# A change to a kernel

A Trainium2 kernel in Tile. Each change is traced through the code before it is run; then its result is given, and at the end why.

## The kernel

This version passes the check below.

~~~python
import math
from contextlib import ExitStack
import concourse.bass as bass
import concourse.tile as tile
from concourse import bass_isa, mybir
from concourse.masks import make_identity
from concourse._compat import with_exitstack
F32 = mybir.dt.float32
AF = mybir.ActivationFunctionType
ALU = mybir.AluOpType
AX = mybir.AxisListType
PSUM = bass.MemoryType.PSUM
DRAM = bass.MemoryType.DRAM
P = 128
TB = 512
NQ = TB // P
EPS_LN = 1e-5
EPS_SM = 1e-15
@with_exitstack
def two_cross_attentions(
    ctx: ExitStack,
    tc: tile.TileContext,
    x: bass.AP,
    xT: bass.AP,
    cT: bass.AP,
    maskT: bass.AP,
    wq0: bass.AP,
    bq0: bass.AP,
    wk0: bass.AP,
    bk0: bass.AP,
    wv0: bass.AP,
    bv0: bass.AP,
    wo0: bass.AP,
    bo0: bass.AP,
    g0: bass.AP,
    b0: bass.AP,
    g0c: bass.AP,
    b0c: bass.AP,
    wq1: bass.AP,
    wk1: bass.AP,
    wv1: bass.AP,
    wo1: bass.AP,
    bo1: bass.AP,
    g1: bass.AP,
    b1: bass.AP,
    out: bass.AP,
):
    nc = tc.nc
    B, S, D = x.shape
    K = maskT.shape[1]
    E = wq0.shape[1]
    H = 16
    DK = E // H
    HD = D // H
    assert K == P and DK == 64 and HD == 32
    ND = D // P
    NE = E // P
    NG = H // 4
    SPB = S // TB
    NB = B * SPB
    scaling = 1.0 / math.sqrt(HD)
    def where(t):
        return t // SPB, (t % SPB) * TB
    ctx.enter_context(tc.manual_schedule(engines={mybir.EngineType.PE}))
    const = ctx.enter_context(tc.tile_pool(name="const", bufs=1))
    dram = ctx.enter_context(tc.tile_pool(name="dram", bufs=1, space=DRAM))
    mpool = ctx.enter_context(tc.tile_pool(name="mpool", bufs=2))
    sp = ctx.enter_context(tc.tile_pool(name="sp", bufs=6))
    p_sc = ctx.enter_context(tc.tile_pool(name="p_sc", bufs=1, space=PSUM))
    p_mm = ctx.enter_context(tc.tile_pool(name="p_mm", bufs=2, space=PSUM))
    p_av = ctx.enter_context(tc.tile_pool(name="p_av", bufs=2, space=PSUM))
    ident = const.tile([P, P], F32, tag="ident", name="ident")
    make_identity(nc, ident)
    eps_sm = const.tile([P, 1], F32, tag="eps", name="eps_sm")
    nc.vector.memset(eps_sm, EPS_SM)
    mhalf = const.tile([P, 1], F32, tag="mhalf", name="mhalf")
    nc.vector.memset(mhalf, -0.5)
    ones = const.tile([P, 32], F32, tag="ones", name="ones")
    nc.vector.memset(ones, 1.0)
    gmax = const.tile([P, NB * NE], F32, tag="gmax", name="gmax")
    nM = const.tile([P, 1], F32, tag="nM", name="nM")
    v0 = const.tile([P, B, E], F32, tag="v0", name="v0")
    k1 = const.tile([P, NG, B * K], F32, tag="k1", name="k1")
    v1 = const.tile([P, B, D], F32, tag="v1", name="v1")
    bq1 = const.tile([P, NG], F32, tag="bq1", name="bq1")
    def weights(pool, w, name, tag=None):
        n, m = w.shape
        sb = pool.tile([P, n // P, m], F32, tag=tag or name, name=name)
        nc.sync.dma_start(sb, w.rearrange("(c p) m -> p c m", p=P))
        return sb
    def columns(pool, v, name):
        sb = pool.tile(list(v.shape), F32, tag=name, name=name)
        nc.sync.dma_start(sb, v)
        return sb
    def row(pool, v, name):
        sb = pool.tile([P, v.shape[1]], F32, tag=name, name=name)
        nc.sync.dma_start(sb, v.partition_broadcast(P).rearrange("p o m -> p (o m)"))
        return sb
    def load_mask(t):
        b, q0 = where(t)
        m = mpool.tile([P, TB], F32, tag="mask", name=f"mask_{t}")
        nc.gpsimd.dma_start(m, maskT[b, :, q0 : q0 + TB])
        return m
    scores = {
        (t, e): dram.tile([P, 2 * TB], F32, tag=f"s_{t}_{e}", name=f"s_{t}_{e}")
        for t in range(NB)
        for e in range(NE)
    }
    fetched = {}
    def fetch(t, e):
        s = sp.tile([P, 2, TB], F32, tag="s", name=f"sl_{t}_{e}")
        nc.sync.dma_start(s.rearrange("p j q -> p (j q)"), scores[t, e])
        fetched[t, e] = s
    with tc.tile_pool(name="w1", bufs=1) as w1, tc.tile_pool(name="a2", bufs=2) as a2, tc.tile_pool(
        name="a4", bufs=4
    ) as a4:
        cTs = weights(w1, cT, "cT")
        wk0s = weights(w1, wk0, "wk0", tag="wkv0")
        bk0s = columns(w1, bk0, "bk0")
        bq0s = columns(w1, bq0, "bq0")
        wq0s = weights(w1, wq0, "wq0")
        def load_x(t):
            b, q0 = where(t)
            xt = a2.tile([P, ND, TB], F32, tag="xt", name=f"xt_{t}")
            nc.sync.dma_start(xt, xT[b, :, q0 : q0 + TB].rearrange("(c p) q -> p c q", p=P))
            return xt
        loaded = {t: (load_x(t), load_mask(t)) for t in range(2)}
        k0 = w1.tile([P, NE, B * K], F32, tag="k0", name="k0")
        for e in range(NE):
            ps = p_mm.tile([P, TB], F32, tag="mm", name=f"psk0_{e}")
            for c in range(ND):
                nc.tensor.matmul(
                    ps[:, : B * K], wk0s[:, c, e * P : (e + 1) * P], cTs[:, c, :],
                    start=(c == 0), stop=(c == ND - 1),
                )
            nc.vector.tensor_scalar_add(k0[:, e, :], ps[:, : B * K], bk0s[:, e : e + 1])
        wv0s = weights(w1, wv0, "wv0", tag="wkv0")
        bv0s = row(w1, bv0, "bv0")
        wk1s = weights(w1, wk1, "wk1")
        wv1s = weights(w1, wv1, "wv1")
        wo0s = weights(const, wo0, "wo0")
        wq1s = weights(const, wq1, "wq1")
        wo1s = weights(const, wo1, "wo1")
        bo0s, g0s, b0s = row(const, bo0, "bo0"), row(const, g0, "g0"), row(const, b0, "b0")
        bo1s, g1s, b1s = row(w1, bo1, "bo1"), row(const, g1, "g1"), row(const, b1, "b1")
        g0cs, b0cs = columns(w1, g0c, "g0c"), columns(w1, b0c, "b0c")
        def queries(t, e):
            xt = loaded[t][0]
            pool, tag = (p_mm, "mm") if e % 2 == 0 else (p_av, "av")
            ps = pool.tile([P, TB], F32, tag=tag, name=f"psq0_{t}_{e}")
            for c in range(ND):
                nc.tensor.matmul(
                    ps, wq0s[:, c, e * P : (e + 1) * P], xt[:, c, :],
                    start=(c == 0), stop=(c == ND - 1),
                )
            q = a4.tile([P, TB], F32, tag="q", name=f"q0_{t}_{e}")
            nc.scalar.activation(q, ps, AF.Identity, bias=bq0s[:, e : e + 1])
            return q
        def masked_scores(t, e0, qs):
            b, _ = where(t)
            mask = loaded[t][1]
            st = p_sc.tile([P, 2, 2, TB], F32, tag="sc", name=f"st_{t}_{e0}")
            for n, q in enumerate(qs):
                for j in range(2):
                    rows = slice(j * DK, (j + 1) * DK)
                    nc.tensor.matmul(
                        st[:, n, j, :], k0[rows, e0 + n, b * K : (b + 1) * K], q[rows, :],
                        start=True, stop=True,
                    )
            for n in range(2):
                sm = a4.tile([P, 2, TB], F32, tag="sm", name=f"sm_{t}_{e0 + n}")
                i = t * NE + e0 + n
                nc.vector.tensor_tensor_reduce(
                    out=sm, in0=st[:, n], in1=mask.unsqueeze(1).to_broadcast([P, 2, TB]),
                    scale=1.0, scalar=-3.4028234e38, op0=ALU.mult, op1=ALU.max,
                    accum_out=gmax[:, i : i + 1],
                )
                nc.sync.dma_start(scores[t, e0 + n], sm.rearrange("p j q -> p (j q)"))
        held = None
        for t in range(NB):
            if t not in loaded:
                loaded[t] = (load_x(t), load_mask(t))
            for e in range(0, NE, 2):
                qs = [queries(t, e), queries(t, e + 1)]
                if held is not None:
                    masked_scores(*held)
                held = (t, e, qs)
        masked_scores(*held)
        top = a2.tile([P, 1], F32, tag="top", name="top")
        nc.vector.tensor_reduce(top, gmax, AX.X, ALU.max)
        whole = a2.tile([P, 1], F32, tag="top", name="whole")
        nc.gpsimd.partition_all_reduce(whole, top, P, bass_isa.ReduceOp.max)
        nc.vector.tensor_scalar_mul(nM, whole, -1.0)
        for b in range(B):
            for n in range(E // TB):
                ps = p_mm.tile([P, TB], F32, tag="mm", name=f"psv0_{b}_{n}")
                for c in range(ND):
                    nc.tensor.matmul(
                        ps, cTs[:, c, b * K : (b + 1) * K], wv0s[:, c, n * TB : (n + 1) * TB],
                        start=(c == 0), stop=(c == ND - 1),
                    )
                nc.vector.tensor_tensor(
                    v0[:, b, n * TB : (n + 1) * TB], ps, bv0s[:, n * TB : (n + 1) * TB], ALU.add
                )
        for b in range(B):
            ps = p_av.tile([P, TB], F32, tag="av", name=f"psv1_{b}")
            for c in range(ND):
                nc.tensor.matmul(
                    ps, cTs[:, c, b * K : (b + 1) * K], wv1s[:, c, :],
                    start=(c == 0), stop=(c == ND - 1),
                )
            nc.scalar.copy(v1[:, b, :], ps)
        for g in range(NG):
            ps = p_mm.tile([P, TB], F32, tag="mm", name=f"psk1_{g}")
            for c in range(ND):
                nc.tensor.matmul(
                    ps[:, : B * K], wk1s[:, c, g * P : (g + 1) * P], cTs[:, c, :],
                    start=(c == 0), stop=(c == ND - 1),
                )
            nc.scalar.copy(k1[:, g, :], ps[:, : B * K])
        ps = p_av.tile([P, TB], F32, tag="av", name="psbq1")
        for g in range(NG):
            for c in range(ND):
                nc.tensor.matmul(
                    ps[:, g : g + 1], wq1s[:, c, g * P : (g + 1) * P], b0cs[:, c : c + 1],
                    start=(c == 0), stop=(c == ND - 1),
                )
        nc.vector.tensor_copy(bq1, ps[:, :NG])
        for c in range(ND):
            nc.vector.tensor_scalar_mul(wq1s[:, c, :], wq1s[:, c, :], g0cs[:, c : c + 1])
        nc.gpsimd.tensor_tensor(b0s, b0s, bo1s, ALU.add)
    two = ctx.enter_context(tc.tile_pool(name="two", bufs=2, reuse_waits="tile"))
    one = ctx.enter_context(tc.tile_pool(name="one", bufs=1, reuse_waits="tile"))
    up = ctx.enter_context(tc.tile_pool(name="up", bufs=6, reuse_waits="tile"))
    eight = ctx.enter_context(tc.tile_pool(name="eight", bufs=8, reuse_waits="tile"))
    small = ctx.enter_context(tc.tile_pool(name="small", bufs=6, reuse_waits="tile"))
    sel = one.tile([P, NG, K], F32, tag="sel", name="sel")
    for g in range(NG):
        for r in range(4):
            rows = slice(32 * r, 32 * (r + 1))
            nc.vector.tensor_scalar(
                sel[rows, g, :], ident[rows, 32 * r + g : 32 * r + g + 1].to_broadcast([32, K]),
                -1.0, None, ALU.mult,
            )
    tops = [one.tile([P, NQ, P], F32, tag=f"tops{n}", name=f"tops{n}") for n in range(2)]
    for n in range(2):
        nc.gpsimd.memset(tops[n], 0.0)
    probs0, uTs, masks = {}, {}, {}
    def front0(t, e):
        if e == 0:
            masks[t] = load_mask(t)
        if (t, e) not in fetched:
            fetch(t, e)
        s = fetched.pop((t, e))
        nc.scalar.activation(s, s, AF.Exp, bias=nM)
        engine = nc.vector if t == 0 and e % 2 else nc.gpsimd
        engine.tensor_tensor(s, s, masks[t].unsqueeze(1).to_broadcast([P, 2, TB]), ALU.mult)
        probs0[t, e] = s
    def attend0(t, g):
        b, _ = where(t)
        p = [probs0[t, 2 * g + j // 2][:, j % 2, :] for j in range(4)]
        ps = p_av.tile([P, TB], F32, tag="av", name=f"den0_{t}_{g}")
        for j in range(4):
            nc.tensor.matmul(ps[32 * j : 32 * (j + 1), :], ones, p[j], start=True, stop=True)
        den = two.tile([P, TB], F32, tag="den", name=f"dens0_{t}_{g}")
        nc.scalar.activation(den, ps, AF.Identity, bias=eps_sm)
        nc.vector.reciprocal(den, den)
        u = up.tile([P, 2, TB], F32, tag="uT", name=f"uT_{t}_{g}")
        for half in range(2):
            ps = p_av.tile([P, TB], F32, tag="av", name=f"u0_{t}_{g}_{half}")
            for j in range(4):
                d = (4 * g + j) * DK + half * 32
                nc.tensor.matmul(
                    ps[32 * j : 32 * (j + 1), :], v0[:, b, d : d + 32], p[j], start=True, stop=True
                )
            nc.scalar.copy(u[:, half, :], ps)
            nc.gpsimd.tensor_tensor(u[:, half, :], u[:, half, :], den, ALU.mult)
        uTs[t, g] = u
    def statistics(z, name):
        bn = small.tile([P, 6], F32, tag="bn", name=f"bn{name}")
        nc.vector.bn_stats(bn, z)
        mv = small.tile([P, 2], F32, tag="mv", name=f"mv{name}")
        nc.vector.bn_aggr(mv, bn)
        rstd = small.tile([P, 1], F32, tag="rstd", name=f"rstd{name}")
        nc.vector.tensor_scalar_add(rstd, mv[:, 1:2], EPS_LN)
        nc.gpsimd.tensor_tensor(rstd, rstd, mhalf, ALU.pow)
        shift = small.tile([P, 1], F32, tag="shift", name=f"shift{name}")
        nc.vector.scalar_tensor_tensor(shift, mv[:, 0:1], -1.0, rstd, ALU.mult, ALU.mult)
        return rstd, shift
    zs, ys, open0 = {}, {}, {}
    def project0(t, i, half):
        b, q0 = where(t)
        if half == 0:
            xb = eight.tile([P, D], F32, tag="z", name=f"z_{t}_{i}")
            nc.sync.dma_start(xb, x[b, q0 + i * P : q0 + (i + 1) * P, :])
            nc.gpsimd.tensor_tensor(xb, xb, bo0s, ALU.add)
            open0[t, i] = xb, p_mm.tile([P, D], F32, tag="mm", name=f"pso0_{t}_{i}")
        xb, ps = open0[t, i]
        for n in range(4 * half, 4 * half + 4):
            nc.tensor.matmul(
                ps, uTs[t, n // 2][:, n % 2, i * P : (i + 1) * P], wo0s[:, n, :],
                start=(n == 0), stop=(n == NE - 1),
            )
        if half == 0:
            return
        nc.vector.tensor_tensor(xb, ps, xb, ALU.add)
        rstd, shift = statistics(xb, f"0_{t}_{i}")
        nc.scalar.activation(xb, xb, AF.Identity, bias=shift, scale=rstd)
        y = eight.tile([P, D], F32, tag="y", name=f"y_{t}_{i}")
        nc.gpsimd.tensor_tensor(y, xb, g0s, ALU.mult)
        nc.gpsimd.tensor_tensor(y, y, b0s, ALU.add)
        zs[t, i], ys[t, i] = xb, y
    yTs, q1s = {}, {}
    def turn(t, i):
        if i == 0:
            yTs[t] = one.tile([P, ND, TB], F32, tag="yT", name=f"yT_{t}")
        z = zs.pop((t, i))
        tr = p_mm.tile([P, ND, P], F32, tag="mm", name=f"tr_{t}_{i}")
        for c in range(ND):
            nc.tensor.transpose(tr[:, c, :], z[:, c * P : (c + 1) * P], ident)
        nc.scalar.copy(yTs[t][:, :, i * P : (i + 1) * P], tr)
    def queries1(t, g):
        if g == 0:
            q1s[t] = one.tile([P, NG, TB], F32, tag="q1", name=f"q1_{t}")
        ps = p_mm.tile([P, TB], F32, tag="mm", name=f"psq1_{t}_{g}")
        for c in range(ND):
            nc.tensor.matmul(
                ps, wq1s[:, c, g * P : (g + 1) * P], yTs[t][:, c, :],
                start=(c == 0), stop=(c == ND - 1),
            )
        nc.scalar.activation(q1s[t][:, g, :], ps, AF.Identity, bias=bq1[:, g : g + 1])
    def maxima(t, g):
        b, _ = where(t)
        ps = p_sc.tile([P, 4, NQ, K], F32, tag="sc", name=f"mx_{t}_{g}")
        for i in range(NQ):
            for r in range(4):
                rows = slice(32 * r, 32 * (r + 1))
                nc.tensor.matmul(
                    ps[:, r, i, :], q1s[t][rows, g, i * P : (i + 1) * P],
                    k1[rows, g, b * K : (b + 1) * K], start=True, stop=True,
                )
        to = tops[t % 2].rearrange("p i (r n) -> p r i n", n=32)[:, :, :, g : g + 1]
        nc.vector.tensor_reduce(to.rearrange("p r i o -> p r (i o)"), ps, AX.X, ALU.max)
    tTs = {}
    def turn_maxima(t):
        tr = p_mm.tile([P, NQ, P], F32, tag="mm", name=f"trm_{t}")
        for i in range(NQ):
            nc.tensor.transpose(tr[:, i, :], tops[t % 2][:, i, :], ident)
        tT = two.tile([P, TB], F32, tag="tT", name=f"tT_{t}")
        nc.vector.tensor_copy(tT, tr.rearrange("p i q -> p (i q)"))
        tTs[t] = tT
    probs1, ctxs = {}, {}
    def scores1(t, g):
        b, _ = where(t)
        ps = p_sc.tile([P, 4, TB], F32, tag="sc", name=f"s1_{t}_{g}")
        for r in range(4):
            rows = slice(32 * r, 32 * (r + 1))
            nc.tensor.matmul(
                ps[:, r, :], k1[rows, g, b * K : (b + 1) * K], q1s[t][rows, g, :],
                start=True, stop=False,
            )
        for r in range(4):
            rows = slice(32 * r, 32 * (r + 1))
            nc.tensor.matmul(ps[:, r, :], sel[rows, g, :], tTs[t][rows, :], start=False, stop=True)
        p1 = two.tile([P, 4, TB], F32, tag="p1", name=f"p1_{t}_{g}")
        nc.scalar.activation(p1, ps, AF.Exp, scale=scaling)
        probs1[t, g] = p1
    def attend1(t, g):
        b, _ = where(t)
        p1 = probs1.pop((t, g))
        if g == 0:
            ctxs[t] = two.tile([P, NG, TB], F32, tag="ctx", name=f"ctx_{t}")
        ps = p_av.tile([P, TB], F32, tag="av", name=f"den1_{t}_{g}")
        for r in range(4):
            nc.tensor.matmul(
                ps[32 * r : 32 * (r + 1), :], ones, p1[:, r, :], start=True, stop=True
            )
        den = two.tile([P, TB], F32, tag="den", name=f"dens1_{t}_{g}")
        nc.scalar.copy(den, ps)
        nc.vector.reciprocal(den, den)
        ps = p_av.tile([P, TB], F32, tag="av", name=f"u1_{t}_{g}")
        for r in range(4):
            h = 4 * g + r
            nc.tensor.matmul(
                ps[32 * r : 32 * (r + 1), :], v1[:, b, h * HD : (h + 1) * HD], p1[:, r, :],
                start=True, stop=True,
            )
        nc.scalar.copy(ctxs[t][:, g, :], ps)
        nc.vector.tensor_tensor(ctxs[t][:, g, :], ctxs[t][:, g, :], den, ALU.mult)
    def project1(t, i):
        b, q0 = where(t)
        y = ys.pop((t, i))
        ps = p_mm.tile([P, D], F32, tag="mm", name=f"pso1_{t}_{i}")
        for g in range(NG):
            nc.tensor.matmul(
                ps, ctxs[t][:, g, i * P : (i + 1) * P], wo1s[:, g, :],
                start=(g == 0), stop=(g == NG - 1),
            )
        nc.vector.tensor_tensor(y, ps, y, ALU.add)
        rstd, shift = statistics(y, f"1_{t}_{i}")
        nc.scalar.activation(y, y, AF.Identity, bias=shift, scale=rstd)
        nc.gpsimd.tensor_tensor(y, y, g1s, ALU.mult)
        nc.gpsimd.tensor_tensor(y, y, b1s, ALU.add)
        nc.sync.dma_start(out[b, q0 + i * P : q0 + (i + 1) * P, :], y)
    def fronts(t, g):
        front0(t, 2 * g)
        front0(t, 2 * g + 1)
    def steps(t):
        X, M, S, V = maxima, turn_maxima, scores1, attend1
        F, A, Pr, T, Q, E = fronts, attend0, project0, turn, queries1, project1
        n, f, l = t + 1, t + 2, t - 1
        return [
            (F, f, 0), (X, t, 0), (E, l, 0), (X, t, 1), (E, l, 1), (F, f, 1), (X, t, 2), (E, l, 2),
            (X, t, 3), (E, l, 3), (A, f, 0), (Pr, n, 0, 0), (M, t), (Pr, n, 0, 1), (S, t, 0),
            (Pr, n, 1, 0), (F, f, 2), (S, t, 1), (V, t, 0), (Pr, n, 1, 1), (S, t, 2), (V, t, 1),
            (Pr, n, 2, 0), (A, f, 1), (S, t, 3), (V, t, 2), (Pr, n, 2, 1), (F, f, 3), (Pr, n, 3, 0),
            (V, t, 3), (Pr, n, 3, 1), (A, f, 2), (T, n, 0), (T, n, 1), (T, n, 2), (A, f, 3), (T, n, 3),
            (Q, n, 0), (Q, n, 1), (Q, n, 2), (Q, n, 3),
        ]
    for t in range(-2, NB + 1):
        for step, of, *rest in steps(t):
            if 0 <= of < NB:
                step(of, *rest)
def kernel(**inputs):
    import numpy as np
    import concourse.bacc as bacc
    from concourse.bass_utils import run_bass_kernel_spmd
    a = {k: np.asarray(v) for k, v in inputs.items()}
    x, cx, mask = a["x"], a["ctx_1024"], a["mask_BxSxS2_ik1"]
    def columns(v):
        return v.reshape(-1, P).T
    wo0 = a["L0_xattn_Wo"]
    laid = {
        "x": x,
        "xT": x.transpose(0, 2, 1),
        "cT": cx.reshape(-1, cx.shape[-1]).T,
        "maskT": mask.transpose(0, 2, 1),
        "wq0": a["L0_xattn_Wq"],
        "bq0": columns(a["L0_xattn_bq"]),
        "wk0": a["L0_xattn_Wk"],
        "bk0": columns(a["L0_xattn_bk"]),
        "wv0": a["L0_xattn_Wv"],
        "bv0": a["L0_xattn_bv"][None],
        "wo0": wo0.reshape(4, 4, 2, 32, -1).transpose(0, 2, 1, 3, 4).reshape(wo0.shape),
        "bo0": a["L0_xattn_bo"][None],
        "g0": a["L0_xattn_gamma"][None],
        "b0": a["L0_xattn_beta"][None],
        "g0c": columns(a["L0_xattn_gamma"]),
        "b0c": columns(a["L0_xattn_beta"]),
        "wq1": a["L1_xattn_Wq"].T,
        "wk1": a["L1_xattn_Wk"].T,
        "wv1": a["L1_xattn_Wv"].T,
        "wo1": a["L1_xattn_Wo"].T,
        "bo1": a["L1_xattn_bo"][None],
        "g1": a["L1_xattn_ln_gamma"][None],
        "b1": a["L1_xattn_ln_beta"][None],
    }
    nc = bacc.Bacc("TRN2", target_bir_lowering=False, num_devices=1)
    arrays, args = {}, []
    for name, v in laid.items():
        v = np.ascontiguousarray(v)
        arrays[f"in_{name}_dram"] = v
        args.append(
            nc.dram_tensor(f"in_{name}_dram", v.shape, mybir.dt.from_np(v.dtype), kind="ExternalInput").ap()
        )
    res = nc.dram_tensor("out_0_dram", x.shape, F32, kind="ExternalOutput").ap()
    with tile.TileContext(nc) as tc:
        two_cross_attentions(tc, *args, res)
    r = run_bass_kernel_spmd(nc, [arrays], core_ids=[0])
    return r.results[0]["out_0_dram"]
~~~

## The check

Each version is built for the chip and then run in the instruction-level simulator with its race detector on. The run must end, and the outputs must be finite and agree with the reference within bounds. A version can fail by a data race, a semaphore race, a deadlock, NaN or inf, wrong values, a read of memory that it has not written, or a refusal by the build. The simulator fills memory that was never written with NaN and refuses most reads of bytes that still belong to an earlier tile. Tile gives a tile its slot at its first write; tiles of one tag take their slots in the order in which the code first writes them, while other ready work may be reordered; a deadlock over slots is found when the kernel is built.

## Change 1, to the kernel above

~~~diff
--- before.py
+++ after.py
@@ -16,6 +16,7 @@
 NQ = TB // P
 EPS_LN = 1e-5
 EPS_SM = 1e-15
+LAG = 2
 @with_exitstack
 def two_cross_attentions(
     ctx: ExitStack,
@@ -61,33 +62,34 @@
     scaling = 1.0 / math.sqrt(HD)
     def where(t):
         return t // SPB, (t % SPB) * TB
-    ctx.enter_context(tc.manual_schedule(engines={mybir.EngineType.PE}))
+    E_ = mybir.EngineType
+    ctx.enter_context(
+        tc.manual_schedule(engines={E_.PE, E_.Activation, E_.DVE, E_.Pool, E_.SP})
+    )
     const = ctx.enter_context(tc.tile_pool(name="const", bufs=1))
+    xs = ctx.enter_context(tc.tile_pool(name="xs", bufs=2))
     dram = ctx.enter_context(tc.tile_pool(name="dram", bufs=1, space=DRAM))
-    mpool = ctx.enter_context(tc.tile_pool(name="mpool", bufs=2))
-    sp = ctx.enter_context(tc.tile_pool(name="sp", bufs=6))
     p_sc = ctx.enter_context(tc.tile_pool(name="p_sc", bufs=1, space=PSUM))
     p_mm = ctx.enter_context(tc.tile_pool(name="p_mm", bufs=2, space=PSUM))
     p_av = ctx.enter_context(tc.tile_pool(name="p_av", bufs=2, space=PSUM))
+    def mm_tile(name):
+        return p_mm.tile([P, TB], F32, tag="mm", name=name)
+    def av_tile(name):
+        return p_av.tile([P, TB], F32, tag="av", name=name)
     ident = const.tile([P, P], F32, tag="ident", name="ident")
     make_identity(nc, ident)
-    eps_sm = const.tile([P, 1], F32, tag="eps", name="eps_sm")
-    nc.vector.memset(eps_sm, EPS_SM)
     mhalf = const.tile([P, 1], F32, tag="mhalf", name="mhalf")
     nc.vector.memset(mhalf, -0.5)
     ones = const.tile([P, 32], F32, tag="ones", name="ones")
     nc.vector.memset(ones, 1.0)
-    gmax = const.tile([P, NB * NE], F32, tag="gmax", name="gmax")
-    nM = const.tile([P, 1], F32, tag="nM", name="nM")
-    v0 = const.tile([P, B, E], F32, tag="v0", name="v0")
+    ncs = const.tile([P, NB * NE], F32, tag="ncs", name="ncs")
     k1 = const.tile([P, NG, B * K], F32, tag="k1", name="k1")
     v1 = const.tile([P, B, D], F32, tag="v1", name="v1")
     bq1 = const.tile([P, NG], F32, tag="bq1", name="bq1")
-    def weights(pool, w, name, tag=None):
-        n, m = w.shape
-        sb = pool.tile([P, n // P, m], F32, tag=tag or name, name=name)
-        nc.sync.dma_start(sb, w.rearrange("(c p) m -> p c m", p=P))
-        return sb
+    wide = const.tile([P, 2 * ND, TB], F32, tag="wide", name="wq0")
+    wq0s = wide.rearrange("p c m -> p (c m)").rearrange("p (c m) -> p c m", c=ND)
+    def chunks(w):
+        return w.rearrange("(c p) m -> p c m", p=P)
     def columns(pool, v, name):
         sb = pool.tile(list(v.shape), F32, tag=name, name=name)
         nc.sync.dma_start(sb, v)
@@ -96,186 +98,238 @@
         sb = pool.tile([P, v.shape[1]], F32, tag=name, name=name)
         nc.sync.dma_start(sb, v.partition_broadcast(P).rearrange("p o m -> p (o m)"))
         return sb
-    def load_mask(t):
-        b, q0 = where(t)
-        m = mpool.tile([P, TB], F32, tag="mask", name=f"mask_{t}")
-        nc.gpsimd.dma_start(m, maskT[b, :, q0 : q0 + TB])
-        return m
-    scores = {
-        (t, e): dram.tile([P, 2 * TB], F32, tag=f"s_{t}_{e}", name=f"s_{t}_{e}")
+    u_dram = {
+        (t, g): dram.tile([P, 2 * TB], F32, tag=f"u_{t}_{g}", name=f"u_{t}_{g}")
         for t in range(NB)
-        for e in range(NE)
+        for g in range(NG)
     }
-    fetched = {}
-    def fetch(t, e):
-        s = sp.tile([P, 2, TB], F32, tag="s", name=f"sl_{t}_{e}")
-        nc.sync.dma_start(s.rearrange("p j q -> p (j q)"), scores[t, e])
-        fetched[t, e] = s
+    halves = [range(0, NB // 2), range(NB // 2, NB)]
+    den_dram = [
+        dram.tile([len(h) * H, TB], F32, tag=f"den_{n}", name=f"den_{n}") for n, h in enumerate(halves)
+    ]
+    r_dram = [
+        dram.tile([len(h) * H, TB], F32, tag=f"r_{n}", name=f"r_{n}") for n, h in enumerate(halves)
+    ]
+    def den_rows(of, t, g):
+        r0 = (t % (NB // 2)) * H + 4 * g
+        return of[t // (NB // 2)][r0 : r0 + 4, :]
     with tc.tile_pool(name="w1", bufs=1) as w1, tc.tile_pool(name="a2", bufs=2) as a2, tc.tile_pool(
         name="a4", bufs=4
-    ) as a4:
-        cTs = weights(w1, cT, "cT")
-        wk0s = weights(w1, wk0, "wk0", tag="wkv0")
+    ) as a4, tc.tile_pool(name="a8", bufs=8) as a8:
+        cTs = w1.tile([P, ND, B * K], F32, tag="cT", name="cT")
+        nc.sync.dma_start(cTs, chunks(cT))
+        first = w1.tile([P, 2 * ND, TB], F32, tag="first", name="wk0")
+        wk0s = first.rearrange("p c m -> p (c m)").rearrange("p (c m) -> p c m", c=ND)
+        W = 2 * P
+        nc.sync.dma_start(wk0s[:, :, :W], chunks(wk0)[:, :, :W])
         bk0s = columns(w1, bk0, "bk0")
         bq0s = columns(w1, bq0, "bq0")
-        wq0s = weights(w1, wq0, "wq0")
         def load_x(t):
             b, q0 = where(t)
-            xt = a2.tile([P, ND, TB], F32, tag="xt", name=f"xt_{t}")
+            xt = xs.tile([P, ND, TB], F32, tag="xt", name=f"xt_{t}")
             nc.sync.dma_start(xt, xT[b, :, q0 : q0 + TB].rearrange("(c p) q -> p c q", p=P))
             return xt
-        loaded = {t: (load_x(t), load_mask(t)) for t in range(2)}
+        def load_mask(t):
+            b, q0 = where(t)
+            m = a4.tile([P, TB], F32, tag="mask", name=f"mask_{t}")
+            nc.gpsimd.dma_start(m, maskT[b, :, q0 : q0 + TB])
+            return m
+        masks = {0: load_mask(0)}
+        xts = {0: load_x(0)}
+        nc.sync.dma_start(wq0s[:, :, :W], chunks(wq0)[:, :, :W])
+        for n in range(1, E // W):
+            at = slice(n * W, (n + 1) * W)
+            nc.sync.dma_start(wk0s[:, :, at], chunks(wk0)[:, :, at])
+            nc.sync.dma_start(wq0s[:, :, at], chunks(wq0)[:, :, at])
+        wv0s = w1.tile([P, ND, E], F32, tag="wv0", name="wv0")
+        nc.sync.dma_start(wv0s, chunks(wv0))
+        bv0s = row(w1, bv0, "bv0")
         k0 = w1.tile([P, NE, B * K], F32, tag="k0", name="k0")
-        for e in range(NE):
-            ps = p_mm.tile([P, TB], F32, tag="mm", name=f"psk0_{e}")
+        v0 = w1.tile([P, B, E], F32, tag="v0", name="v0")
+        def keys0(e):
+            ps = mm_tile(f"psk0_{e}")
             for c in range(ND):
                 nc.tensor.matmul(
                     ps[:, : B * K], wk0s[:, c, e * P : (e + 1) * P], cTs[:, c, :],
                     start=(c == 0), stop=(c == ND - 1),
                 )
             nc.vector.tensor_scalar_add(k0[:, e, :], ps[:, : B * K], bk0s[:, e : e + 1])
-        wv0s = weights(w1, wv0, "wv0", tag="wkv0")
-        bv0s = row(w1, bv0, "bv0")
-        wk1s = weights(w1, wk1, "wk1")
-        wv1s = weights(w1, wv1, "wv1")
-        wo0s = weights(const, wo0, "wo0")
-        wq1s = weights(const, wq1, "wq1")
-        wo1s = weights(const, wo1, "wo1")
-        bo0s, g0s, b0s = row(const, bo0, "bo0"), row(const, g0, "g0"), row(const, b0, "b0")
-        bo1s, g1s, b1s = row(w1, bo1, "bo1"), row(const, g1, "g1"), row(const, b1, "b1")
-        g0cs, b0cs = columns(w1, g0c, "g0c"), columns(w1, b0c, "b0c")
-        def queries(t, e):
-            xt = loaded[t][0]
-            pool, tag = (p_mm, "mm") if e % 2 == 0 else (p_av, "av")
-            ps = pool.tile([P, TB], F32, tag=tag, name=f"psq0_{t}_{e}")
+        def values0(b, n):
+            ps = mm_tile(f"psv0_{b}_{n}")
+            at = slice(n * TB, (n + 1) * TB)
             for c in range(ND):
                 nc.tensor.matmul(
-                    ps, wq0s[:, c, e * P : (e + 1) * P], xt[:, c, :],
+                    ps, cTs[:, c, b * K : (b + 1) * K], wv0s[:, c, at],
+                    start=(c == 0), stop=(c == ND - 1),
+                )
+            nc.vector.tensor_tensor(v0[:, b, at], ps, bv0s[:, at], ALU.add)
+        def queries0(t, e):
+            ps = mm_tile(f"psq0_{t}_{e}")
+            for c in range(ND):
+                nc.tensor.matmul(
+                    ps, wq0s[:, c, e * P : (e + 1) * P], xts[t][:, c, :],
                     start=(c == 0), stop=(c == ND - 1),
                 )
             q = a4.tile([P, TB], F32, tag="q", name=f"q0_{t}_{e}")
             nc.scalar.activation(q, ps, AF.Identity, bias=bq0s[:, e : e + 1])
             return q
-        def masked_scores(t, e0, qs):
+        tops0, probs0 = {}, {}
+        def scores0(t, g, qs):
             b, _ = where(t)
-            mask = loaded[t][1]
-            st = p_sc.tile([P, 2, 2, TB], F32, tag="sc", name=f"st_{t}_{e0}")
+            st = p_sc.tile([P, 2, 2, TB], F32, tag="sc", name=f"st_{t}_{g}")
             for n, q in enumerate(qs):
                 for j in range(2):
                     rows = slice(j * DK, (j + 1) * DK)
                     nc.tensor.matmul(
-                        st[:, n, j, :], k0[rows, e0 + n, b * K : (b + 1) * K], q[rows, :],
+                        st[:, n, j, :], k0[rows, 2 * g + n, b * K : (b + 1) * K], q[rows, :],
                         start=True, stop=True,
                     )
+            top = a2.tile([P, 2], F32, tag="top", name=f"top_{t}_{g}")
             for n in range(2):
-                sm = a4.tile([P, 2, TB], F32, tag="sm", name=f"sm_{t}_{e0 + n}")
-                i = t * NE + e0 + n
+                sm = a8.tile([P, 2, TB], F32, tag="sm", name=f"sm_{t}_{2 * g + n}")
                 nc.vector.tensor_tensor_reduce(
-                    out=sm, in0=st[:, n], in1=mask.unsqueeze(1).to_broadcast([P, 2, TB]),
+                    out=sm, in0=st[:, n], in1=masks[t].unsqueeze(1).to_broadcast([P, 2, TB]),
                     scale=1.0, scalar=-3.4028234e38, op0=ALU.mult, op1=ALU.max,
-                    accum_out=gmax[:, i : i + 1],
-                )
-                nc.sync.dma_start(scores[t, e0 + n], sm.rearrange("p j q -> p (j q)"))
-        held = None
-        for t in range(NB):
-            if t not in loaded:
-                loaded[t] = (load_x(t), load_mask(t))
-            for e in range(0, NE, 2):
-                qs = [queries(t, e), queries(t, e + 1)]
-                if held is not None:
-                    masked_scores(*held)
-                held = (t, e, qs)
-        masked_scores(*held)
-        top = a2.tile([P, 1], F32, tag="top", name="top")
-        nc.vector.tensor_reduce(top, gmax, AX.X, ALU.max)
-        whole = a2.tile([P, 1], F32, tag="top", name="whole")
-        nc.gpsimd.partition_all_reduce(whole, top, P, bass_isa.ReduceOp.max)
-        nc.vector.tensor_scalar_mul(nM, whole, -1.0)
-        for b in range(B):
-            for n in range(E // TB):
-                ps = p_mm.tile([P, TB], F32, tag="mm", name=f"psv0_{b}_{n}")
-                for c in range(ND):
+                    accum_out=top[:, n : n + 1],
+                )
+                probs0[t, 2 * g + n] = sm
+            tops0[t, g] = top
+        def exponentials0(t, g, both=False):
+            top = tops0.pop((t, g))
+            whole = a2.tile([P, 2], F32, tag="whole", name=f"whole_{t}_{g}")
+            nc.gpsimd.partition_all_reduce(whole, top, P, bass_isa.ReduceOp.max)
+            i = t * NE + 2 * g
+            nc.vector.tensor_scalar_mul(ncs[:, i : i + 2], whole, -1.0)
+            for n in range(2):
+                s = probs0[t, 2 * g + n]
+                nc.scalar.activation(s, s, AF.Exp, bias=ncs[:, i + n : i + n + 1])
+                engine = nc.vector if both and n else nc.gpsimd
+                engine.tensor_tensor(
+                    s, s, masks[t].unsqueeze(1).to_broadcast([P, 2, TB]), ALU.mult
+                )
+        def attend0(t, g):
+            b, _ = where(t)
+            p = [probs0[t, 2 * g + j // 2][:, j % 2, :] for j in range(4)]
+            ps = av_tile(f"den0_{t}_{g}")
+            for j in range(4):
+                nc.tensor.matmul(ps[32 * j : 32 * (j + 1), :], ones, p[j], start=True, stop=True)
+            den = a2.tile([P, TB], F32, tag="den", name=f"dens0_{t}_{g}")
+            nc.scalar.copy(den, ps)
+            u = a4.tile([P, 2, TB], F32, tag="u", name=f"u0_{t}_{g}")
+            for half in range(2):
+                ps = av_tile(f"psu0_{t}_{g}_{half}")
+                for j in range(4):
+                    d = (4 * g + j) * DK + half * 32
                     nc.tensor.matmul(
-                        ps, cTs[:, c, b * K : (b + 1) * K], wv0s[:, c, n * TB : (n + 1) * TB],
-                        start=(c == 0), stop=(c == ND - 1),
+                        ps[32 * j : 32 * (j + 1), :], v0[:, b, d : d + 32], p[j],
+                        start=True, stop=True,
                     )
-                nc.vector.tensor_tensor(
-                    v0[:, b, n * TB : (n + 1) * TB], ps, bv0s[:, n * TB : (n + 1) * TB], ALU.add
-                )
-        for b in range(B):
-            ps = p_av.tile([P, TB], F32, tag="av", name=f"psv1_{b}")
+                nc.scalar.copy(u[:, half, :], ps)
+            nc.sync.dma_start(
+                den_rows(den_dram, t, g), den.rearrange("(j n) q -> j n q", n=32)[:, 0, :]
+            )
+            nc.sync.dma_start(u_dram[t, g], u.rearrange("p j q -> p (j q)"))
+        bo0s, g0s, b0s = row(const, bo0, "bo0"), row(const, g0, "g0"), row(const, b0, "b0")
+        bo1s, g1s, b1s = row(w1, bo1, "bo1"), row(const, g1, "g1"), row(const, b1, "b1")
+        b0cs = columns(const, b0c, "b0c")
+        g0cs = columns(const, g0c, "g0c")
+        order = [(t, g) for t in range(NB) for g in range(NG)]
+        for j, (t, g) in enumerate(order):
+            if g == 0 and t + 1 < NB:
+                xts[t + 1] = load_x(t + 1)
+                masks[t + 1] = load_mask(t + 1)
+            if t == 0:
+                keys0(2 * g)
+                keys0(2 * g + 1)
+            if j in (1, 9):
+                for n in range(E // TB):
+                    values0(j // 9, n)
+            if j == 4:
+                w = w1.tile([P, 2 * ND, TB], F32, tag="first", name="wkv1")
+                wk1s, wv1s = w[:, :ND, :], w[:, ND:, :]
+                nc.sync.dma_start(wk1s, chunks(wk1))
+                nc.sync.dma_start(wv1s, chunks(wv1))
+            if j == 5:
+                nc.gpsimd.tensor_tensor(b0s, b0s, bo1s, ALU.add)
+            qs = [queries0(t, 2 * g)]
+            if j >= 1:
+                exponentials0(*order[j - 1])
+            qs.append(queries0(t, 2 * g + 1))
+            if j >= LAG:
+                attend0(*order[j - LAG])
+            scores0(t, g, qs)
+        wq1s, wo1s = wide[:, :ND, :], wide[:, ND:, :]
+        nc.sync.dma_start(wq1s, chunks(wq1))
+        wo0s = []
+        for n in range(2):
+            w = xs.tile([P, ND, TB], F32, tag="xt", name=f"wo0_{n}")
+            nc.sync.dma_start(w, chunks(wo0)[:, n * ND : (n + 1) * ND, :])
+            wo0s.append(w)
+        nc.sync.dma_start(wo1s, chunks(wo1))
+        def values1(b):
+            ps = mm_tile(f"psv1_{b}")
             for c in range(ND):
                 nc.tensor.matmul(
                     ps, cTs[:, c, b * K : (b + 1) * K], wv1s[:, c, :],
                     start=(c == 0), stop=(c == ND - 1),
                 )
             nc.scalar.copy(v1[:, b, :], ps)
-        for g in range(NG):
-            ps = p_mm.tile([P, TB], F32, tag="mm", name=f"psk1_{g}")
+        def keys1(g):
+            ps = mm_tile(f"psk1_{g}")
             for c in range(ND):
                 nc.tensor.matmul(
                     ps[:, : B * K], wk1s[:, c, g * P : (g + 1) * P], cTs[:, c, :],
                     start=(c == 0), stop=(c == ND - 1),
                 )
             nc.scalar.copy(k1[:, g, :], ps[:, : B * K])
-        ps = p_av.tile([P, TB], F32, tag="av", name="psbq1")
+        two_ncs = w1.tile([P, NB * NE, 2], F32, tag="two_ncs", name="two_ncs")
+        nM = w1.tile([P, 1], F32, tag="nM", name="nM")
+        rel = w1.tile([P, 1], F32, tag="rel", name="rel")
+        dens = w1.tile([P, TB], F32, tag="dens", name="dens")
+        def reciprocals0(n):
+            rows = slice(n * P // 2, (n + 1) * P // 2)
+            nc.sync.dma_start(dens[rows, :], den_dram[n])
+            nc.vector.tensor_scalar(dens[rows, :], dens[rows, :], rel[rows, :], None, ALU.add)
+            nc.vector.reciprocal(dens[rows, :], dens[rows, :])
+            nc.sync.dma_start(r_dram[n], dens[rows, :])
+        values1(0)
+        exponentials0(*order[-1], both=True)
+        nc.vector.tensor_copy(two_ncs, ncs.unsqueeze(2).to_broadcast([P, NB * NE, 2]))
+        nc.vector.tensor_reduce(nM, ncs, AX.X, ALU.min)
         for g in range(NG):
-            for c in range(ND):
-                nc.tensor.matmul(
-                    ps[:, g : g + 1], wq1s[:, c, g * P : (g + 1) * P], b0cs[:, c : c + 1],
-                    start=(c == 0), stop=(c == ND - 1),
-                )
-        nc.vector.tensor_copy(bq1, ps[:, :NG])
-        for c in range(ND):
-            nc.vector.tensor_scalar_mul(wq1s[:, c, :], wq1s[:, c, :], g0cs[:, c : c + 1])
-        nc.gpsimd.tensor_tensor(b0s, b0s, bo1s, ALU.add)
-    two = ctx.enter_context(tc.tile_pool(name="two", bufs=2, reuse_waits="tile"))
-    one = ctx.enter_context(tc.tile_pool(name="one", bufs=1, reuse_waits="tile"))
-    up = ctx.enter_context(tc.tile_pool(name="up", bufs=6, reuse_waits="tile"))
-    eight = ctx.enter_context(tc.tile_pool(name="eight", bufs=8, reuse_waits="tile"))
-    small = ctx.enter_context(tc.tile_pool(name="small", bufs=6, reuse_waits="tile"))
-    sel = one.tile([P, NG, K], F32, tag="sel", name="sel")
-    for g in range(NG):
-        for r in range(4):
-            rows = slice(32 * r, 32 * (r + 1))
-            nc.vector.tensor_scalar(
-                sel[rows, g, :], ident[rows, 32 * r + g : 32 * r + g + 1].to_broadcast([32, K]),
-                -1.0, None, ALU.mult,
-            )
-    tops = [one.tile([P, NQ, P], F32, tag=f"tops{n}", name=f"tops{n}") for n in range(2)]
-    for n in range(2):
-        nc.gpsimd.memset(tops[n], 0.0)
-    probs0, uTs, masks = {}, {}, {}
-    def front0(t, e):
-        if e == 0:
-            masks[t] = load_mask(t)
-        if (t, e) not in fetched:
-            fetch(t, e)
-        s = fetched.pop((t, e))
-        nc.scalar.activation(s, s, AF.Exp, bias=nM)
-        engine = nc.vector if t == 0 and e % 2 else nc.gpsimd
-        engine.tensor_tensor(s, s, masks[t].unsqueeze(1).to_broadcast([P, 2, TB]), ALU.mult)
-        probs0[t, e] = s
-    def attend0(t, g):
-        b, _ = where(t)
-        p = [probs0[t, 2 * g + j // 2][:, j % 2, :] for j in range(4)]
-        ps = p_av.tile([P, TB], F32, tag="av", name=f"den0_{t}_{g}")
-        for j in range(4):
-            nc.tensor.matmul(ps[32 * j : 32 * (j + 1), :], ones, p[j], start=True, stop=True)
-        den = two.tile([P, TB], F32, tag="den", name=f"dens0_{t}_{g}")
-        nc.scalar.activation(den, ps, AF.Identity, bias=eps_sm)
-        nc.vector.reciprocal(den, den)
+            keys1(g)
+        attend0(*order[-2])
+        trc = av_tile("trc")
+        nc.tensor.transpose(trc[:, :P], two_ncs.rearrange("p i j -> p (i j)"), ident)
+        nc.vector.tensor_scalar(rel, trc[:, 0:1], nM, 80.0, ALU.subtract, ALU.min)
+        nc.scalar.activation(rel, rel, AF.Exp)
+        nc.vector.tensor_scalar_mul(rel, rel, EPS_SM)
+        reciprocals0(0)
+        values1(1)
+        attend0(*order[-1])
+        reciprocals0(1)
+    two = ctx.enter_context(tc.tile_pool(name="two", bufs=2))
+    one = ctx.enter_context(tc.tile_pool(name="one", bufs=1))
+    up = ctx.enter_context(tc.tile_pool(name="up", bufs=8))
+    eight = ctx.enter_context(tc.tile_pool(name="eight", bufs=8))
+    late = ctx.enter_context(tc.tile_pool(name="late", bufs=12))
+    small = ctx.enter_context(tc.tile_pool(name="small", bufs=8))
+    uTs, zs, ys, open0 = {}, {}, {}, {}
+    def fetch(t, g):
         u = up.tile([P, 2, TB], F32, tag="uT", name=f"uT_{t}_{g}")
-        for half in range(2):
-            ps = p_av.tile([P, TB], F32, tag="av", name=f"u0_{t}_{g}_{half}")
-            for j in range(4):
-                d = (4 * g + j) * DK + half * 32
-                nc.tensor.matmul(
-                    ps[32 * j : 32 * (j + 1), :], v0[:, b, d : d + 32], p[j], start=True, stop=True
-                )
-            nc.scalar.copy(u[:, half, :], ps)
-            nc.gpsimd.tensor_tensor(u[:, half, :], u[:, half, :], den, ALU.mult)
-        uTs[t, g] = u
+        nc.sync.dma_start(u.rearrange("p j q -> p (j q)"), u_dram[t, g])
+        r = small.tile([P, TB], F32, tag="r", name=f"r_{t}_{g}")
+        nc.sync.dma_start(r, den_rows(r_dram, t, g).unsqueeze(1).to_broadcast([4, 32, TB]))
+        uTs[t, g] = u, r
+    def normalise(t, g):
+        u, r = uTs[t, g]
+        nc.gpsimd.tensor_tensor(u, u, r.unsqueeze(1).to_broadcast([P, 2, TB]), ALU.mult)
+    def residual(t, i):
+        b, q0 = where(t)
+        z = eight.tile([P, D], F32, tag="z", name=f"z_{t}_{i}")
+        nc.sync.dma_start(z, x[b, q0 + i * P : q0 + (i + 1) * P, :])
+        nc.gpsimd.tensor_tensor(z, z, bo0s, ALU.add)
+        zs[t, i] = z
     def statistics(z, name):
         bn = small.tile([P, 6], F32, tag="bn", name=f"bn{name}")
         nc.vector.bn_stats(bn, z)
@@ -283,46 +337,56 @@
         nc.vector.bn_aggr(mv, bn)
         rstd = small.tile([P, 1], F32, tag="rstd", name=f"rstd{name}")
         nc.vector.tensor_scalar_add(rstd, mv[:, 1:2], EPS_LN)
+        shift = small.tile([P, 1], F32, tag="shift", name=f"shift{name}")
+        nc.vector.tensor_scalar_mul(shift, mv[:, 0:1], -1.0)
         nc.gpsimd.tensor_tensor(rstd, rstd, mhalf, ALU.pow)
-        shift = small.tile([P, 1], F32, tag="shift", name=f"shift{name}")
-        nc.vector.scalar_tensor_tensor(shift, mv[:, 0:1], -1.0, rstd, ALU.mult, ALU.mult)
+        nc.gpsimd.tensor_tensor(shift, shift, rstd, ALU.mult)
         return rstd, shift
-    zs, ys, open0 = {}, {}, {}
     def project0(t, i, half):
-        b, q0 = where(t)
         if half == 0:
-            xb = eight.tile([P, D], F32, tag="z", name=f"z_{t}_{i}")
-            nc.sync.dma_start(xb, x[b, q0 + i * P : q0 + (i + 1) * P, :])
-            nc.gpsimd.tensor_tensor(xb, xb, bo0s, ALU.add)
-            open0[t, i] = xb, p_mm.tile([P, D], F32, tag="mm", name=f"pso0_{t}_{i}")
-        xb, ps = open0[t, i]
+            open0[t, i] = mm_tile(f"pso0_{t}_{i}")
+        ps = open0[t, i]
         for n in range(4 * half, 4 * half + 4):
             nc.tensor.matmul(
-                ps, uTs[t, n // 2][:, n % 2, i * P : (i + 1) * P], wo0s[:, n, :],
+                ps, uTs[t, n // 2][0][:, n % 2, i * P : (i + 1) * P], wo0s[half][:, n % 4, :],
                 start=(n == 0), stop=(n == NE - 1),
             )
         if half == 0:
             return
-        nc.vector.tensor_tensor(xb, ps, xb, ALU.add)
-        rstd, shift = statistics(xb, f"0_{t}_{i}")
-        nc.scalar.activation(xb, xb, AF.Identity, bias=shift, scale=rstd)
-        y = eight.tile([P, D], F32, tag="y", name=f"y_{t}_{i}")
-        nc.gpsimd.tensor_tensor(y, xb, g0s, ALU.mult)
+        z = zs[t, i]
+        nc.vector.tensor_tensor(z, ps, z, ALU.add)
+        zs[t, i] = z, statistics(z, f"0_{t}_{i}")
+    def norm0(t, i):
+        z, (rstd, shift) = zs[t, i]
+        nc.scalar.activation(z, z, AF.Identity, bias=shift, scale=rstd)
+        y = late.tile([P, D], F32, tag="y", name=f"y_{t}_{i}")
+        nc.gpsimd.tensor_tensor(y, z, g0s, ALU.mult)
         nc.gpsimd.tensor_tensor(y, y, b0s, ALU.add)
-        zs[t, i], ys[t, i] = xb, y
+        zs[t, i], ys[t, i] = z, y
     yTs, q1s = {}, {}
     def turn(t, i):
         if i == 0:
             yTs[t] = one.tile([P, ND, TB], F32, tag="yT", name=f"yT_{t}")
         z = zs.pop((t, i))
-        tr = p_mm.tile([P, ND, P], F32, tag="mm", name=f"tr_{t}_{i}")
+        tr = (mm_tile if i % 2 else av_tile)(f"tr_{t}_{i}").rearrange("p (c q) -> p c q", c=ND)
         for c in range(ND):
             nc.tensor.transpose(tr[:, c, :], z[:, c * P : (c + 1) * P], ident)
         nc.scalar.copy(yTs[t][:, :, i * P : (i + 1) * P], tr)
+    def fold():
+        ps = av_tile("psbq1")
+        for g in range(NG):
+            for c in range(ND):
+                nc.tensor.matmul(
+                    ps[:, g : g + 1], wq1s[:, c, g * P : (g + 1) * P], b0cs[:, c : c + 1],
+                    start=(c == 0), stop=(c == ND - 1),
+                )
+        nc.vector.tensor_copy(bq1, ps[:, :NG])
+        for c in range(ND):
+            nc.vector.tensor_scalar_mul(wq1s[:, c, :], wq1s[:, c, :], g0cs[:, c : c + 1])
     def queries1(t, g):
         if g == 0:
             q1s[t] = one.tile([P, NG, TB], F32, tag="q1", name=f"q1_{t}")
-        ps = p_mm.tile([P, TB], F32, tag="mm", name=f"psq1_{t}_{g}")
+        ps = mm_tile(f"psq1_{t}_{g}")
         for c in range(ND):
             nc.tensor.matmul(
                 ps, wq1s[:, c, g * P : (g + 1) * P], yTs[t][:, c, :],
@@ -343,13 +407,13 @@
         nc.vector.tensor_reduce(to.rearrange("p r i o -> p r (i o)"), ps, AX.X, ALU.max)
     tTs = {}
     def turn_maxima(t):
-        tr = p_mm.tile([P, NQ, P], F32, tag="mm", name=f"trm_{t}")
+        tr = mm_tile(f"trm_{t}")
         for i in range(NQ):
-            nc.tensor.transpose(tr[:, i, :], tops[t % 2][:, i, :], ident)
+            nc.tensor.transpose(tr[:, i * P : (i + 1) * P], tops[t % 2][:, i, :], ident)
         tT = two.tile([P, TB], F32, tag="tT", name=f"tT_{t}")
-        nc.vector.tensor_copy(tT, tr.rearrange("p i q -> p (i q)"))
+        nc.vector.tensor_copy(tT, tr)
         tTs[t] = tT
-    probs1, ctxs = {}, {}
+    probs1, ctxs, dens1 = {}, {}, {}
     def scores1(t, g):
         b, _ = where(t)
         ps = p_sc.tile([P, 4, TB], F32, tag="sc", name=f"s1_{t}_{g}")
@@ -370,15 +434,14 @@
         p1 = probs1.pop((t, g))
         if g == 0:
             ctxs[t] = two.tile([P, NG, TB], F32, tag="ctx", name=f"ctx_{t}")
-        ps = p_av.tile([P, TB], F32, tag="av", name=f"den1_{t}_{g}")
+        ps = av_tile(f"den1_{t}_{g}")
         for r in range(4):
             nc.tensor.matmul(
                 ps[32 * r : 32 * (r + 1), :], ones, p1[:, r, :], start=True, stop=True
             )
         den = two.tile([P, TB], F32, tag="den", name=f"dens1_{t}_{g}")
         nc.scalar.copy(den, ps)
-        nc.vector.reciprocal(den, den)
-        ps = p_av.tile([P, TB], F32, tag="av", name=f"u1_{t}_{g}")
+        ps = av_tile(f"u1_{t}_{g}")
         for r in range(4):
             h = 4 * g + r
             nc.tensor.matmul(
@@ -386,41 +449,69 @@
                 start=True, stop=True,
             )
         nc.scalar.copy(ctxs[t][:, g, :], ps)
+        nc.vector.reciprocal(den, den)
         nc.vector.tensor_tensor(ctxs[t][:, g, :], ctxs[t][:, g, :], den, ALU.mult)
     def project1(t, i):
-        b, q0 = where(t)
-        y = ys.pop((t, i))
-        ps = p_mm.tile([P, D], F32, tag="mm", name=f"pso1_{t}_{i}")
+        y = ys[t, i]
+        ps = mm_tile(f"pso1_{t}_{i}")
         for g in range(NG):
             nc.tensor.matmul(
                 ps, ctxs[t][:, g, i * P : (i + 1) * P], wo1s[:, g, :],
                 start=(g == 0), stop=(g == NG - 1),
             )
         nc.vector.tensor_tensor(y, ps, y, ALU.add)
-        rstd, shift = statistics(y, f"1_{t}_{i}")
+        ys[t, i] = y, statistics(y, f"1_{t}_{i}")
+    def norm1(t, i):
+        b, q0 = where(t)
+        y, (rstd, shift) = ys.pop((t, i))
         nc.scalar.activation(y, y, AF.Identity, bias=shift, scale=rstd)
         nc.gpsimd.tensor_tensor(y, y, g1s, ALU.mult)
         nc.gpsimd.tensor_tensor(y, y, b1s, ALU.add)
         nc.sync.dma_start(out[b, q0 + i * P : q0 + (i + 1) * P, :], y)
-    def fronts(t, g):
-        front0(t, 2 * g)
-        front0(t, 2 * g + 1)
+    X, M, S, V, E1, O = maxima, turn_maxima, scores1, attend1, project1, norm1
+    L, N, R, Pr, Z, T, Q = fetch, normalise, residual, project0, norm0, turn, queries1
     def steps(t):
-        X, M, S, V = maxima, turn_maxima, scores1, attend1
-        F, A, Pr, T, Q, E = fronts, attend0, project0, turn, queries1, project1
         n, f, l = t + 1, t + 2, t - 1
+        if n < NB:
+            return [
+                (X, t, 0), (Pr, n, 0, 0), (L, f, 0), (X, t, 1), (Pr, n, 0, 1), (X, t, 2), (L, f, 1),
+                (Pr, n, 1, 0), (Z, n, 0), (X, t, 3), (Pr, n, 1, 1), (Pr, n, 2, 0), (Z, n, 1),
+                (N, f, 0), (M, t), (Pr, n, 2, 1), (L, f, 2), (S, t, 0), (Pr, n, 3, 0), (Z, n, 2),
+                (N, f, 1), (S, t, 1), (V, t, 0), (Pr, n, 3, 1), (L, f, 3), (S, t, 2), (V, t, 1),
+                (Z, n, 3), (E1, l, 0), (N, f, 2), (S, t, 3), (V, t, 2), (E1, l, 1), (O, l, 0),
+                (N, f, 3), (V, t, 3), (E1, l, 2), (O, l, 1), (R, f, 0), (E1, l, 3), (R, f, 1),
+                (T, n, 0), (T, n, 1), (O, l, 2), (T, n, 2), (T, n, 3), (R, f, 2), (O, l, 3),
+                (Q, n, 0), (R, f, 3), (Q, n, 1), (Q, n, 2), (Q, n, 3),
+            ]
         return [
-            (F, f, 0), (X, t, 0), (E, l, 0), (X, t, 1), (E, l, 1), (F, f, 1), (X, t, 2), (E, l, 2),
-            (X, t, 3), (E, l, 3), (A, f, 0), (Pr, n, 0, 0), (M, t), (Pr, n, 0, 1), (S, t, 0),
-            (Pr, n, 1, 0), (F, f, 2), (S, t, 1), (V, t, 0), (Pr, n, 1, 1), (S, t, 2), (V, t, 1),
-            (Pr, n, 2, 0), (A, f, 1), (S, t, 3), (V, t, 2), (Pr, n, 2, 1), (F, f, 3), (Pr, n, 3, 0),
-            (V, t, 3), (Pr, n, 3, 1), (A, f, 2), (T, n, 0), (T, n, 1), (T, n, 2), (A, f, 3), (T, n, 3),
-            (Q, n, 0), (Q, n, 1), (Q, n, 2), (Q, n, 3),
+            (X, t, 0), (E1, l, 0), (X, t, 1), (E1, l, 1), (O, l, 0), (X, t, 2), (E1, l, 2), (O, l, 1),
+            (X, t, 3), (E1, l, 3), (O, l, 2), (M, t), (O, l, 3), (S, t, 0), (S, t, 1), (V, t, 0),
+            (S, t, 2), (V, t, 1), (S, t, 3), (V, t, 2), (V, t, 3),
         ]
-    for t in range(-2, NB + 1):
-        for step, of, *rest in steps(t):
+    def go(steps):
+        for step, of, *rest in steps:
             if 0 <= of < NB:
                 step(of, *rest)
+    for g in range(NG):
+        L(0, g)
+        R(0, g)
+        N(0, g)
+    sel = one.tile([P, NG, K], F32, tag="sel", name="sel")
+    for g in range(NG):
+        for r in range(4):
+            rows = slice(32 * r, 32 * (r + 1))
+            nc.vector.tensor_scalar(
+                sel[rows, g, :], ident[rows, 32 * r + g : 32 * r + g + 1].to_broadcast([32, K]),
+                -1.0, None, ALU.mult,
+            )
+    tops = [one.tile([P, NQ, P], F32, tag=f"tops{n}", name=f"tops{n}") for n in range(2)]
+    for n in range(2):
+        nc.vector.memset(tops[n], 0.0)
+    fold()
+    for t in range(-1, NB):
+        go(steps(t))
+    last = NB - 1
+    go([(E1, last, 0), (E1, last, 1), (O, last, 0), (E1, last, 2), (O, last, 1), (E1, last, 3), (O, last, 2), (O, last, 3)])
 def kernel(**inputs):
     import numpy as np
     import concourse.bacc as bacc
~~~

### Trace

1. The hunks in order.
- `LAG = 2` is added.
- `manual_schedule` now covers PE, ACT, DVE, Pool and SP. Pool `xs` is new; `mpool`, `sp`, `gmax` and `eps_sm` go. `ncs` and `wide` (wq0, later wq1 and wo1) join `const`.
- DRAM `scores` becomes `u_dram`, `den_dram` and `r_dram`. Pool `a8` is new, and tag `first` holds wk0, then wk1 and wv1.
- Layer-0 exp and attention move into phase 1, with one maximum per (t, e). `rel` rescales the epsilon, and `reciprocals0` is new.
- Phase-2 pools lose `reuse_waits`: `up` 8, `late` 12, `small` 8. `normalise`, `residual`, `norm0`, `norm1` and `fold` are new, and `fetch` is rewritten.
- `statistics` moves the shift product to Pool. There is a new step list and prologue.

2. Shapes. The asserts give E=1024, D=512, ND=4, NE=8, NG=4. S is not printed. The transpose of `two_ncs` into `trc[:, :P]` has NB*16 columns, and `dens[rows]` has 64 rows against `den_dram[n]` with (NB/2)*16 rows. Both give NB=8. `values0(j // 9, n)` at j=1 and j=9 gives B=2, so SPB=4.

3. SBUF in phase 1, KiB per partition.
- `const`: ident 0.5, ncs 0.25, k1 4, v1 4, wide 16, five rows 10, small tiles about 0.3. Total about 35.
- `xs`: 2×8 = 16.
- `w1`: cT 4, first 16, wv0 16, bv0 4, k0 8, v0 8, bo1 2, dens 2, two_ncs 0.5, small tiles. Total about 60.7.
- `a2`: den 4 and small tiles.
- `a4`: mask 8, q 8, u 16, total 32.
- `a8`: 8×4 = 32.
The sum is about 180. The Trainium skill, "SBUF — State Buffer", gives about 208 KiB usable, so phase 1 fits.

4. SBUF in phase 2.
- `const` 35 and `xs` 16.
- `two`: tT 4, p1 16, ctx 16, den 4, total 40.
- `one`: yT 8, q1 8, sel 2, tops 4, total 22.
- `up` 32, `eight` (z only) 16, `late` 24.
- `small`: r 16, plus four tags of 8 slots at 32 B, 1 KiB.
In bytes, `const` is 512+32+128+256+4096+4096+32+16384+10240+64 = 35840. The others are 16384, 40960, 22528, 32768, 16384, 24576 and 17408. The total is 206848 against about 212,800, which leaves about 6,000 bytes. PSUM stays at 4+2+2 = 8 banks, and every mm and av tile is one bank.

5. Slots in phase 1 under a fixed order: does a write wait on a reader issued later on its own engine?
- `xt`, 2 slots: load t+1 comes at g=0 of t. xt_{t-1} was last read by `queries0` in the previous block.
- `mask`, 4 slots: the last reader is `exponentials0`, one j later.
- `sm`, 8 slots: `scores0` at j takes the pair of j-4, which was read by `attend0` at j-2. Four are live at most.
- `q`, 4 slots, is consumed in the same j. `top` and `whole` are consumed one j later.
- `wkv1` at j=4 reuses `first`, last read by `keys0(7)` at j=3.
- `wo0_0` and `wo0_1` reuse xt_6 and xt_7 after the last `queries0`.
- mm groups close before the next one opens.
No cycle forms here.

6. Writers before readers. `v0[:, 0]` is written at j=1 and first read at j=2. `v0[:, 1]` is written at j=9 and first read for t=4 at j=18. `k0[:, 2g:2g+2]` is written before `scores0(0, g)`. In the loop `attend0` covers order[0..29] and `exponentials0` covers order[0..30]. The tail adds exp of 31 and attend of 30 and 31. All 64 columns of `ncs` are written before `two_ncs` and `nM` read them. `dma_start(wq1s, ...)` overwrites `wide` after its last traced read by `queries0`, on the same tile. `fold()` precedes `(Q, 0, ·)` in steps(-1), and `b0s += bo1s` at j=5 precedes `norm0`.

7. Is the epsilon right? The old probabilities are exp(s−M)·m / (Σ+eps). With the local maximum c, the new form is exp(s−c)·m / (Σ' + eps·exp(M−c)). `ncs` = −c and `nM` = min(−c) = −M, so `trc − nM` = M−c, which is at least 0 and capped at 80. exp(80) is 5.5e34, finite. The row of `two_ncs` is (t·8+e)·2+j = t·16+head. The `den_rows` row is (t%4)·16+4g+j, and half n adds 64n, giving t·16+4g+j. The head of `p[j]` is 2(2g+j//2)+j%2 = 4g+j. For t=5, g=2, j=1 both give row 89. `partition_all_reduce` leaves every partition equal, so column 0 of `trc` serves. The fp32 transpose writes all 128 partitions.

8. Operand legality. In `reciprocals0(1)`, `dens[64:128]` and `rel[64:128]` start on the same partition. The `den[...][:, 0, :]` source steps 32 partitions in dim 0 and belongs to a DMA. The Trainium skill, "DMA: Bandwidth & Descriptors", warns of partition steps in non-leading dims, and here the only later dim is the contiguous q. The `r` load has a DRAM source [4, 32, 512] with a zero step, which that page allows for a source, and 65536 elements on both sides. Whether the builder takes a 3-D source against a 2-D destination is not printed. The Pool product of `shift` and `rstd` uses SBUF only. It reads `rstd` in the partitions that the same Q7 core wrote, with a tracked dependency.

9. mm slots in steps(t), 2 slots. Only `pso0` stays open across steps. Between (Pr,n,2,0) and (Pr,n,2,1) comes `(M, t)`, which takes the other slot. That slot held pso0_1, read by the DVE add issued earlier. Between the halves of i=0, 1 and 3 lie only X, S, V and DMA steps. `tr` alternates av and mm, and each is copied at once.

10. Phase-2 SBUF slots.
- `uT` and `r`, 8 slots: L(f, g) takes the slot of (t, g), read by Pr and N in earlier steps.
- `z`, 8 slots: R(f) takes z_t, popped by T in steps(t−1).
- `y`, 12 slots: Z(n) takes y of t−2, stored by O in steps(t−1).
- `ctx`, 2 slots: V(t,0) takes ctx_{t−2}, read by E1 in steps(t−1). In steps(7), E1(6) precedes V(7,0).
- `p1`, 2 slots: S2 follows V0, and S3 follows V1.
- `q1` and `yT`: Q(n,0) follows S(t,3), and T(n,0) follows the previous Q.
- `rstd` and `shift`: E1(l,3) is consumed by O(l,3) and Pr(n,3) by Z(n,3), so at most two are open.
The `sc` tile passes X to X and S to S, with readers on DVE and ACT that are issued directly after their matmuls.

11. Coverage. The prologue does L, R, N for t=0, with N after `reciprocals0(0)` has written `r_dram[0]`. steps(−1..5) fetch t=1..7, and steps(−1..6) project t=0..7. E1 and O run for l=0..5 in steps 1..6, for l=6 in steps(7) and for t=7 in the final `go`. `wo0s[half][:, n % 4]` equals chunk n. All 32 output blocks are stored.

12. Weighing. No certain fault was found in space, slots or indices. The possible ones are a build refusal of the broadcast `r` load or of the narrow SBUF margin, then a race as the phase-2 pools take over phase-1 bytes. The riskiest new access is the DRAM round trip through `den_dram` and `r_dram`. It is closed by `nc.sync.dma_start(r_dram[n], dens[rows, :])` standing before every `fetch` on a pool tile that Tile tracks. The version is expected to pass.

Verdict before the run: it passes the check (chance of passing: 66 in 100).

### Result

The version passed the check. It also gave the right result on a Trainium2 chip.

## Why change 1 passed

A near version read memory that it had not written, or went out of bounds:

~~~text
RuntimeError: Attempt to read data for sbuf tensor v0_158 (id: 22) accessed memory that's uninitialized
~~~

From that version to this one:

~~~diff
--- before.py
+++ after.py
@@ -142,4 +142,6 @@
             nc.sync.dma_start(wk0s[:, :, at], chunks(wk0)[:, :, at])
             nc.sync.dma_start(wq0s[:, :, at], chunks(wq0)[:, :, at])
+        wv0s = w1.tile([P, ND, E], F32, tag="wv0", name="wv0")
+        nc.sync.dma_start(wv0s, chunks(wv0))
         bv0s = row(w1, bv0, "bv0")
         k0 = w1.tile([P, NE, B * K], F32, tag="k0", name="k0")
@@ -153,10 +155,4 @@
                 )
             nc.vector.tensor_scalar_add(k0[:, e, :], ps[:, : B * K], bk0s[:, e : e + 1])
-        wv0s = []
-        def load_wv0():
-            w = w1.tile([P, 2 * ND, TB], F32, tag="first", name="wv0")
-            w = w.rearrange("p c m -> p (c m)").rearrange("p (c m) -> p c m", c=ND)
-            nc.sync.dma_start(w, chunks(wv0))
-            wv0s.append(w)
         def values0(b, n):
             ps = mm_tile(f"psv0_{b}_{n}")
@@ -164,5 +160,5 @@
             for c in range(ND):
                 nc.tensor.matmul(
-                    ps, cTs[:, c, b * K : (b + 1) * K], wv0s[0][:, c, at],
+                    ps, cTs[:, c, b * K : (b + 1) * K], wv0s[:, c, at],
                     start=(c == 0), stop=(c == ND - 1),
                 )
@@ -246,14 +242,14 @@
                 keys0(2 * g)
                 keys0(2 * g + 1)
+            if j in (1, 9):
+                for n in range(E // TB):
+                    values0(j // 9, n)
             if j == 4:
-                nc.gpsimd.tensor_tensor(b0s, b0s, bo1s, ALU.add)
-                load_wv0()
-            if 4 < j < 9:
-                values0((j - 5) // 2, (j - 5) % 2)
-            if j == 12:
                 w = w1.tile([P, 2 * ND, TB], F32, tag="first", name="wkv1")
                 wk1s, wv1s = w[:, :ND, :], w[:, ND:, :]
                 nc.sync.dma_start(wk1s, chunks(wk1))
                 nc.sync.dma_start(wv1s, chunks(wv1))
+            if j == 5:
+                nc.gpsimd.tensor_tensor(b0s, b0s, bo1s, ALU.add)
             qs = [queries0(t, 2 * g)]
             if j >= 1:
~~~

With `LAG = 2`, `attend0(*order[j - LAG])` first runs at j=2 and reads `v0[:, b, d : d + 32]` for t=0, g=0, columns 0 to 255 of batch 0. Those columns come from `values0(0, 0)`.

This version calls `values0(j // 9, n)` under `if j in (1, 9):`. Batch 0 is written at j=1, before its first read at j=2. Batch 1 is written at j=9, before the first read for t=4 at j=18. The early call is possible because `wv0s` has its own tag `"wv0"` and is loaded before the loop.

The near version put wv0 in tag `"first"`, which holds wk0 until `keys0(7)` at j=3. It loaded wv0 at j=4 and wrote `v0` under `if 4 < j < 9:`, so `values0(0, 0)` came at j=5. The reads at j=2, 3 and 4 had no earlier write to wait for, nor had the read of columns 768 to 1023 at j=5, since `values0(0, 1)` came at j=6. The message names `v0_158` as uninitialized. It does not name the instruction, which is likely the matmul at j=2.

The rule comes from the code's order: Tile draws dependencies from the access history in traced order, so a read traced before its first writer reads unwritten bytes. In the kernel before the change, `v0` was filled inside the first pool block, before any `attend0`.

The trace in hindsight. The forecast was right. Step 6 decided it: `v0[:, 0]` written at j=1 and read at j=2, batch 1 at j=9 and j=18. Step 12 named the DRAM round trip as the riskiest access, but the near version broke on `v0`.

Step 4 holds: `small` has the four small tags bn, mv, rstd and shift, with r counted apart, which gives 17408 bytes. Step 9 is false in "only X, S, V and DMA steps": `(Z, n, 0)` lies between the halves of i=1, and `(Z, n, 2)` and `(N, f, 1)` lie between those of i=3. None of them takes an mm tile, so the conclusion stands. Step 5 is wrong about `whole`, which is written and read inside one call of `exponentials0`; only `top` is consumed one j later.

Step 2 inferred NB=8 and B=2 from shapes, since S is not printed. Step 8 left the broadcast `r` load open. The build, the simulator pass and the chip run settle that doubt and the SBUF margin.

To carry over. When a consumer such as `attend0` moves into a lagged loop and its operand is filled under conditions on the loop index, work out the first trip that reads each slice and confirm that the trip writing it comes earlier in code order.
